# A change to a kernel

A Trainium2 kernel in raw Bass. Each change is traced through the code before it is run; then its result is given, and at the end why.

## The inputs

The reference program's inputs, by name, type and shape:

~~~text
x: float32 [16, 64, 256]
ctx_2048: float32 [16, 64, 256]
mask_BxS2_bk0: bool [16, 64]
g_xattn: float32 [2]
g_ffn: float32 [2]
L0_xattn_w: float32 [256]
L0_xattn_u: float32 [256]
L0_ffn_w_gate_up: float32 [2048, 256]
L0_ffn_w_proj: float32 [256, 1024]
L1_ffn_weight: float32 [256, 256]
L1_ffn_weight_scale: float32 []
L1_ffn_bias: float32 [256]
~~~

## The kernel

This version passes the check below. Parts that the changes do not touch are left out, as marked.

~~~python
from contextlib import ExitStack
import concourse.bass as bass
from concourse import mybir
from concourse.alu_op_type import AluOpType as ALU
ACT = mybir.ActivationFunctionType
AX_X = mybir.AxisListType.X
F32 = mybir.dt.float32
BF16 = mybir.dt.bfloat16
FP16 = mybir.dt.float16
U16 = mybir.dt.uint16
U32 = mybir.dt.uint32
U8 = mybir.dt.uint8
P = 128
LN_EPS = 1e-5
RMS_EPS = 2.0 ** -23
GROUP = 64
SCALE_MIN = 1e-8
WARM_FIRST = 4
WARM_FFN = 10
WARM_LAST = 2
BONUS_CAP = 60.0
FP8_MAX = 448.0
FP8_SCALE_MIN = 1e-7
FP8_LEAST_NORMAL = 2.0 ** -6
FP8_MAGIC = 1.5 * 2.0 ** 20
MASKED = 1e30
def gated_blocks(nc, x, ctx_in, mask, g_xattn, g_ffn, w_decay, u_bonus, w_gate_up, w_proj,
                 w_lin, w_lin_scale, b_lin, out):
    B, T, C = x.shape
    H = w_proj.shape[1]
    NTOK = B * T
    TILES = NTOK // P
    CHUNKS = 2
    TPC = TILES // CHUNKS
    CT = TPC * P
    BPC = B // CHUNKS
    CH = C // P
    HT = H // P
    RG = 4
    PAIRS = 6
    PARTS = [(0, TPC, 2), (TPC, 2, 7), (TPC + 2, 2, 6)]
    PART_UNITS = [(0, HT), (HT, HT // 2), (HT + HT // 2, HT // 2)]
    UNITS = 2 * HT
    XT_COUNT = (CH, CH + 1, CH + 2)
    XT_BANK = (3, 7)
    MIX_BANK = (2, 3, 7)
    MSQ_BANK = (2, 7, 4)
    LAST_PART_BANKS = (6, 4)
    BLOCKS = [(0, 1), (1, 2), (3, 2), (5, 2), (7, 1)]
    LAST_BANKS = [(0, 0, 2), (1, 2, 2), (2, 4, 2), (3, 6, 1), (7, 7, 1)]
    GU_PAIRS = 4
    ROW_PAIRS = 2
    WSUM_BANK = (6, 4, 6, 4, 6, 0)
    DEN_BANK = (0, 1)
    NUM_BANK = 2
    assert (C, T, H, CT) == (256, 64, 1024, 512)
    with ExitStack() as ctx:
        def sb(name, shape, dt=F32):
            return ctx.enter_context(nc.sbuf_tensor(name, shape, dt))
        def sem(name):
            return ctx.enter_context(nc.semaphore(name))
        ps = ctx.enter_context(nc.psum_tensor("ps", [P, 8, 512], F32))
        wgu_b = nc.dram_tensor("wgu_b", (2 * H, C), BF16)
        wp_b = nc.dram_tensor("wp_b", (C, H), BF16)
# ... lines 65 to 82 left out
        t_row = sb("t_row", [P, CT])
        wu_rows = sb("wu_rows", [2, C])
        guard_rows = sb("guard_rows", [P, C])
        b_row = sb("b_row", [1, C])
        bg_row = sb("bg_row", [1, C])
        bias_bc = sb("bias_bc", [P, C])
        g_row = sb("g_row", [1, 8])
        ones_row = sb("ones_row", [1, P])
        ones_row_b = sb("ones_row_b", [1, T], BF16)
        masked_bias = sb("masked_bias", [P, 1])
        wu_cols = ps[:, 6, 0:2 * CH].rearrange("p (c k) -> p k c", k=2)
        wcol, ucol = wu_cols[:, 0, :], wu_cols[:, 1, :]
        gate_cols, wls_col = ps[:, 1, 4:8], ps[:, 1, 8:9]
        mask_ps = ps[:, 7, :]
        guard = sb("guard", [P, CH])
        exp_in = sb("exp_in", [P, 2 * CH])
        exp_out = sb("exp_out", [P, 2 * CH])
        diag = sb("diag", [P, CH, P])
        decay, gain = exp_out[:, 0:CH], exp_out[:, CH:2 * CH]
        bonus = sb("bonus", [P, CH])
        tg = sb("tg", [P, 4])
        dec = sb("dec", [P, CH, BPC * (T + 1)])
        kv = sb("kv", [P, CHUNKS * CH, 2, BPC, T + 1])
        sums = sb("sums", [P, CHUNKS * CH, 2, BPC, T + 1])
        ratio = sb("ratio", [P, 2, CHUNKS * CH, CT])
# ... lines 108 to 136 left out
        E = sb("E", [P, TILES, P])
        wls = sb("wls", [P, 1])
        wls_tg = sb("wls_tg", [P, 1])
        wl = sb("wl", [P, CH, C])
# ... lines 141 to 152 left out
        ET = wp_raw[:, 0, :]
# ... lines 154 to 169 left out
        in_wlin = sem("in_wlin")
        in_w = sem("in_w")
        in_u = sem("in_u")
        in_gates = sem("in_gates")
        gates_ps = sem("gates_ps")
        diag_ready = sem("diag_ready")
        gv_ready = sem("gv_ready")
# ... lines 177 to 186 left out
        const_ready = sem("const_ready")
# ... lines 188 to 194 left out
        tg_ready = sem("tg_ready")
        guard_zero = sem("guard_zero")
        guard_row = sem("guard_row")
# ... lines 198 to 278 left out
        ROW_GROUPS = [0, 2, 1, 3]
        QUANT_ORDER = (0, 1, 4, 2, 3, 5)
        def gu_bank(n, up):
            return 4 + 2 * (n % 2) + up if n < HT else 4 + (2 * (n - HT) + up) % 3
        def part_of(n):
            return 0 if n < HT else 1 + (n - HT) // (HT // 2)
        def added(n):
            return n - HT - part_of(n) + 1
        def tiles_of(q):
            return slice(PARTS[q][0], PARTS[q][0] + PARTS[q][1])
        def cols_of(q):
            return slice(PARTS[q][0] * P, (PARTS[q][0] + PARTS[q][1]) * P)
        def by_half(a):
            return a.rearrange("p (c t) -> p c t", c=CH)
        def block_cols(k):
            first, n = BLOCKS[k]
            return slice(CH * first * P, CH * (first + n) * P)
        def block_tokens(k):
            first, n = BLOCKS[k]
            return slice(first * P, (first + n) * P)
        block = ctx.enter_context(nc.Block())
        @block.sync
        def _(sp):
            for q in range(2):
                sp.dma_start(xs[:, 2 * q:2 * q + 2, :], x_t[:, 2 * q:2 * q + 2, :]).then_inc(in_x[q], 16)
            sp.dma_start(ctx_sb[:, 0:TPC, :], ctx_t[:, 0:TPC, :]).then_inc(in_ctx[0], 16)
            sp.dma_start(xs[:, TPC:TILES, :], x_t[:, TPC:TILES, :]).then_inc(in_x[2], 16)
            sp.dma_start(wgu_raw[:, 0, :, :], wgu_t[ROW_GROUPS[0]]).then_inc(in_wgu[0], 16)
            sp.dma_start(ctx_sb[:, TPC:TILES, :], ctx_t[:, TPC:TILES, :]).then_inc(in_ctx[1], 16)
            sp.dma_start(wgu_raw[:, 1, :, :], wgu_t[ROW_GROUPS[1]]).then_inc(in_wgu[1], 16)
            sp.dma_start(wlin_raw[:, :, :], wlin_t).then_inc(in_wlin, 16)
            def projection_in(p):
                for ht in range(4 * (p - GU_PAIRS), 4 * (p - GU_PAIRS) + 4):
                    o = (ht % 4) * C
                    sp.dma_start(wT[:, p, o:o + C], wp_b[:, ht * P:(ht + 1) * P], transpose=True).then_inc(in_wT[p], 16)
            sp.wait_ge(wp_cast, 16)
            projection_in(GU_PAIRS)
            for p in range(ROW_PAIRS, GU_PAIRS):
                g = ROW_GROUPS[p]
                sp.wait_ge(wgu_cast[p - ROW_PAIRS], 16)
                for a in range(CH):
                    sp.dma_start(wT[:, p, a * 512:(a + 1) * 512], wgu_b[g * 512:(g + 1) * 512, a * P:(a + 1) * P],
                                 transpose=True).then_inc(in_wT[p], 16)
            projection_in(GU_PAIRS + 1)
            for k, (bank, first, n) in enumerate(LAST_BANKS):
                sp.wait_ge(fin_ready, k + 1)
                sp.dma_start(out_t[:, first:first + n, :], res[:, first:first + n, :]).then_inc(out_done, 16)
            sp.wait_ge(out_done, 16 * len(LAST_BANKS))
        @block.gpsimd
        def _(pool):
            own = [0]
            def link(ins):
                own[0] += 1
                ins.then_inc(own_p, 1)
                pool.wait_ge(own_p, own[0])
# ... lines 334 to 340 left out
            pool.iota(t_row[:, :], pattern=[[0, BPC], [-1, T]], base=0, channel_multiplier=0,
                      allow_small_or_imprecise_dtypes=True)
            pool.memset(ones_row_b[:, :], 1.0)
            pool.memset(ones_row[:, :], 1.0).then_inc(const_ready, 1)
            pool.memset(kv.rearrange("p k w b t -> p (k w b) t")[:, :, 0:1], 0.0).then_inc(edges_ready, 1)
            def power_and_shift(stage, first, n, count):
                tiles = slice(first, first + n)
                pool.wait_ge(mv_ready[stage], count)
                link(pool.tensor_scalar(ve[:, stage, tiles], mv[:, stage, tiles, 1], LN_EPS, 1.0, ALU.add, ALU.mult))
                link(pool.tensor_tensor(rstd[:, stage, tiles], ve[:, stage, tiles], minus_half[:, 0:n], ALU.pow))
                link(pool.tensor_scalar(nmean[:, tiles], mv[:, stage, tiles, 0], -1.0, 0.0, ALU.mult, ALU.add))
                pool.tensor_tensor(shift[:, tiles], nmean[:, tiles], rstd[:, stage, tiles],
                                   ALU.mult).then_inc(rstd_ready[stage], 1)
            def power(stage, first, n, count):
                tiles = slice(first, first + n)
                pool.wait_ge(mv_ready[stage], count)
                link(pool.tensor_scalar(ve[:, stage, tiles], mv[:, stage, tiles, 1], LN_EPS, 1.0, ALU.add, ALU.mult))
                pool.tensor_tensor(rstd[:, stage, tiles], ve[:, stage, tiles], minus_half[:, 0:n],
                                   ALU.pow).then_inc(rstd_ready[stage], 1)
            def add_bias(k, q):
                pool.wait_ge(xn_ready[3], q + 1)
                pool.tensor_tensor(res[:, 2 * k:2 * k + 2, :], res[:, 2 * k:2 * k + 2, :],
                                   bias_bc[:, :].unsqueeze(1).broadcast_to([P, 2, C]), ALU.add).then_inc(resb_ready, 1)
# ... lines 364 to 366 left out
            pool.memset(masked_bias[:, :], -MASKED).then_inc(edges_ready, 1)
            pool.memset(ones_col[:, :], 1.0)
            pool.memset(E[:, :, :], 0.0).then_inc(edges_ready, 1)
            pool.wait_ge(in_x[2], 16)
            pool.dma_start(wp_b[:, :], w_proj).then_inc(wp_cast, 16)
            for p in range(ROW_PAIRS, GU_PAIRS):
                g = ROW_GROUPS[p]
                pool.dma_start(wgu_b_rows[g], wgu_rows[g]).then_inc(wgu_cast[p - ROW_PAIRS], 16)
            pool.wait_ge(tg_ready, 1)
            pool.tensor_tensor(wls_tg[:, :], wls[:, :], tg[:, 3:4], ALU.mult).then_inc(wls_ready, 1)
            pool.wait_ge(in_bias, 16)
            pool.tensor_scalar(bg_row[:, :], b_row[:, :], tg[0:1, 3:4], 0.0, ALU.mult, ALU.add).then_inc(bias_ready, 1)
            power_and_shift(0, TPC, TPC, 2)
            power_and_shift(1, 0, TPC, 1)
            def sum_squares(n):
                q = part_of(n)
                first = PART_UNITS[q][0]
                pool.wait_ge(sq_ready, n + 1)
                if n == first + 1:
                    pool.tensor_tensor(sqsum[:, q - 1, :], squares[first % 4], squares[n % 4], ALU.add).then_inc(sqsum_ready, 1)
                else:
                    pool.wait_ge(sqsum_ready, added(n - 1))
                    pool.tensor_tensor(sqsum[:, q - 1, :], sqsum[:, q - 1, :], squares[n % 4], ALU.add).then_inc(sqsum_ready, 1)
            def rms_power(q):
                pool.wait_ge(msq_ready, q + 1)
                pool.tensor_tensor(rinv[:, tiles_of(q)], msq[:, tiles_of(q)], minus_half[:, 0:PARTS[q][1]],
                                   ALU.pow).then_inc(rinv_ready, 1)
            def part_power(stage, q):
                power(stage, PARTS[q][0], PARTS[q][1], q + 1)
# ... lines 396 to 399 left out
            for n in (HT + 1, HT + 2, HT + 3):
                sum_squares(n)
            rms_power(1)
            part_power(2, 1)
            sum_squares(HT + 5)
            part_power(3, 0)
            pool.wait_ge(bias_in, 1)
            part_power(3, 1)
            add_bias(2, 1)
            add_bias(3, 2)
        @block.scalar
        def _(act):
            act.preload_act_table_set("exp_and_others")
            act.dma_start(g_row[:, 0:2], g_xattn.rearrange("(a c) -> a c", a=1)).then_inc(in_gates, 16)
            act.dma_start(g_row[:, 2:4], g_ffn.rearrange("(a c) -> a c", a=1)).then_inc(in_gates, 16)
            act.dma_start(g_row[:, 4:5], w_lin_scale.rearrange("(a c) -> a c", a=1)).then_inc(in_gates, 16)
            act.dma_start(wu_rows[0:1, :], w_decay.rearrange("(a c) -> a c", a=1)).then_inc(in_w, 16)
            act.dma_start(wu_rows[1:2, :], u_bonus.rearrange("(a c) -> a c", a=1)).then_inc(in_u, 16)
            act.dma_start(m_row[:, :, :, :], mask_t).then_inc(in_mask, 16)
            act.dma_start(b_row[:, :], b_lin.rearrange("(a c) -> a c", a=1)).then_inc(in_bias, 16)
            act.wait_ge(gates_ps, 1)
            act.activation(wls[:, :], wls_col, ACT.Copy)
            act.activation(tg[:, :], gate_cols, ACT.Tanh).then_inc(tg_ready, 1)
            act.wait_ge(guard_zero, 1)
            act.wait_ge(in_w, 16)
            act.activation(guard_rows[0:1, :], wu_rows[0:1, :], ACT.Relu).then_inc(guard_row, 1)
            act.preload_act_table_set("natural_log_exp_and_others")
            def power_first():
                act.wait_ge(eps_ready, 1)
                act.wait_ge(mv_ready[0], 1)
                act.activation(log_first[:, :], mv[:, 0, 0:TPC, 1], ACT.Ln, bias=ln_eps[:, 0:1]).then_inc(log_ready, 1)
                act.wait_ge(log_ready, 1)
                act.activation(rstd[:, 0, 0:TPC], log_first[:, :], ACT.Exp, scale=-0.5).then_inc(rstd_ready[0], 1)
            def gain_diagonals():
                act.wait_ge(ident_ready, 1)
                act.wait_ge(decay_exp, 1)
                for c in range(CH):
                    ins = act.activation(diag[:, c, :], ident[:, :], ACT.Copy, scale=gain[:, c:c + 1])
                ins.then_inc(diag_ready, 1)
            def decays(c):
                act.wait_ge(dec_0, 2)
                act.wait_ge(decay_exp, 1)
                act.activation(dec[:, c, :], dec[:, c, :], ACT.Copy, scale=decay[:, c:c + 1]).then_inc(dec_ready, 1)
            def mask_bits():
                act.wait_ge(in_mask, 16)
                act.activation(mb_row.rearrange("a i s m -> a (i s m)"), m_row.rearrange("a i s m -> a (i s m)"),
                               ACT.Copy).then_inc(mask_row, 1)
            def front_value(h, c):
                act.wait_ge(vT_ready, CH * h + c + 1)
                bank = c if h else 2 + c
                act.activation(ctxT[:, c, h * CT:(h + 1) * CT], ps[:, bank, :], ACT.Copy).then_inc(ctxT_ready, 1)
            def front_key(k):
                act.wait_ge(kT_ready, k + 1)
                act.activation(kv[:, k, 0, :, 1:T + 1], ps[:, k % CH, :].rearrange("p (b t) -> p b t", t=T),
                               ACT.Exp).then_inc(G_ready, 1)
            def invert(k):
                if k < CH:
                    act.wait_ge(wkv_ps, (1, 3)[k])
                    act.activation(den[:, k, :], ps[:, DEN_BANK[k], :], ACT.Ln).then_inc(ln_den, 1)
                else:
                    act.wait_ge(den_ready, k - CH + 1)
                    act.activation(den[:, k, :], den[:, k, :], ACT.Ln).then_inc(ln_den, 1)
                act.wait_ge(ln_den, k + 1)
                act.activation(den[:, k, :], den[:, k, :], ACT.Exp, scale=-1.0).then_inc(inv_ready, 1)
            def ln_apply(stage, first, n, count):
                act.wait_ge(rstd_ready[stage], count)
                for i in range(first, first + n):
                    ins = act.activation(xn[:, i, :], res[:, i, :], ACT.Identity, scale=rstd[:, stage, i:i + 1],
                                         bias=shift[:, i:i + 1])
                ins.then_inc(xn_ready_act, 1)
            def weights_in(p):
                act.wait_ge(wT_ps, p + 1)
                act.activation(wT[:, p, :], ps[:, 4:6, :].rearrange("p a b -> p (a b)"), ACT.Copy).then_inc(wT_ready, 1)
            def scales_in(n):
                act.wait_ge(wsum_ps, n + 1)
                bank = WSUM_BANK[n]
                act.activation(wscale[:, QUANT_ORDER[n], :], ps[:, bank:bank + 2, :].rearrange("p a b -> p (a b)"), ACT.Copy,
                               scale=1.0 / GROUP).then_inc(wsc_raw, 1)
            def xn_high(g):
                act.wait_ge(xnT_ps, g + 1)
                if g < CH:
                    act.activation(xhi[:, 0, g, :], ps[:, 2 + g, :], ACT.Copy).then_inc(xhi_ready, 1)
                else:
                    o = (g - CH) * 2 * P
                    act.activation(xhi[:, 1, :, o:o + 2 * P], by_half(ps[:, XT_BANK[g - CH], :]), ACT.Copy).then_inc(xhi_ready, 1)
            def mask_in():
                act.wait_ge(edges_ready, 2)
                act.wait_ge(mask_ps_ready, 1)
                act.activation(mask_add.rearrange("p i m -> p (i m)"), mask_ps, ACT.Identity, scale=MASKED,
                               bias=masked_bias[:, 0:1]).then_inc(mask_ready, 1)
            def linear_weight():
                act.wait_ge(wlT_ps, 1)
                act.wait_ge(wls_ready, 1)
                act.activation(wl[:, :, :].rearrange("p c o -> p (c o)"), ps[:, 3, :], ACT.Copy, scale=wls_tg[:, 0:1])
                act.activation(wl_parts[:, 0, :, :].rearrange("p c o -> p (c o)"), ps[:, 3, :], ACT.Copy,
                               scale=wls_tg[:, 0:1]).then_inc(wl_f, 1)
            def bias_spread():
                act.wait_ge(bias_ps, 1)
                act.activation(bias_bc[:, :], ps[:, 2, 0:C], ACT.Copy).then_inc(bias_in, 1)
            power_first()
            act.wait_ge(cols_ready, 2)
            act.activation(exp_out[:, :], exp_in[:, :], ACT.Exp).then_inc(decay_exp, 1)
            decays(0)
            gain_diagonals()
            act.wait_ge(edges_ready, 1)
            front_key(0)
            front_value(0, 0)
            decays(1)
            front_key(1)
            front_value(0, 1)
            mask_bits()
            invert(0)
            invert(1)
            weights_in(0)
            mask_in()
            front_value(1, 0)
            front_value(1, 1)
            weights_in(1)
            scales_in(0)
            ln_apply(0, TPC, TPC, 2)
            scales_in(1)
            linear_weight()
            bias_spread()
            ln_apply(1, 0, TPC, 1)
            front_key(CH)
# ... lines 525 to 529 left out
            scales_in(4)
            act.preload_act_table_set("silu_and_others")
            def silu(n):
                act.wait_ge(gate_ps, n + 1)
                if n >= 2:
                    act.wait_ge(h_ready, n - 1)
                act.activation(sil[:, n % 2, :], ps[:, gu_bank(n, 0), :], ACT.Silu).then_inc(sil_ready, 1)
            def square(n):
                act.wait_ge(h_ready, n + 1)
                if 4 <= n < HT + 3:
                    act.wait_ge(sq_used, n - 3)
                elif n == HT + 3:
                    act.wait_ge(msq_ps, 1)
                elif n >= HT + 4:
                    act.wait_ge(sqsum_ready, added(HT + 3))
                act.activation(squares[n % 4], hidden[n // HT][:, n % HT, :], ACT.Square).then_inc(sq_ready, 1)
            def project_weight(a):
                act.wait_ge(wq_ready, QUANT_ORDER.index(GU_PAIRS + a) + 1)
                act.activation(wpf[:, a, :], wT[:, GU_PAIRS + a, :], ACT.Copy, scale=tg[:, 2:3]).then_inc(wpf_ready, 1)
            def linear_middle():
                act.wait_ge(wl_rest, 1)
                act.activation(wl_parts[:, 1, :, :], wl_res[:, 0, :, :], ACT.Copy).then_inc(wl_mid, 1)
            def q_in(q):
                first, n, bank = PARTS[q]
                if q == 0:
                    for c in range(CH):
                        act.wait_ge(qT_ps, c + 1)
                        act.activation(qT[:, c, cols_of(q)], ps[:, bank + c, :], ACT.Copy).then_inc(qT_ready, 1)
                elif q == 1:
                    act.wait_ge(qT_ps, XT_COUNT[q])
                    act.activation(qT[:, :, cols_of(q)], by_half(ps[:, bank, :]), ACT.Copy).then_inc(qT_ready, 1)
                else:
                    for i in range(n):
                        act.wait_ge(qT_ps, XT_COUNT[q] + i)
                        act.activation(qT[:, :, (first + i) * P:(first + i + 1) * P], by_half(ps[:, LAST_PART_BANKS[i], 0:CH * P]),
                                       ACT.Copy).then_inc(qT_ready, 1)
            def softmax_exp(q):
                act.wait_ge(scs_ready, q + 1)
                for s in range(2):
                    r = slice(64 * s, 64 * s + 64)
                    act.activation(E[r, tiles_of(q), 64 * s:64 * s + 64], scs[r, tiles_of(q), :], ACT.Exp).then_inc(E_ready, 1)
            def attn_in(q):
                first, n, bank = PARTS[q]
                act.wait_ge(ET_ps, q + 1)
                act.activation(ET[:, cols_of(q)], ps[:, bank + (q == 0), 0:n * P], ACT.Copy).then_inc(ET_ready, 1)
            def xn3_in(q, c=0):
                first, n, bank = PARTS[q]
                if q == 0:
                    act.wait_ge(xn3T_ps, c + 1)
                    act.activation(xn3T[:, c, cols_of(q)], ps[:, bank + c, :], ACT.Copy).then_inc(xn3T_ready, 1)
                else:
                    act.wait_ge(xn3T_ps, XT_COUNT[q])
                    act.activation(xn3T[:, :, cols_of(q)], by_half(ps[:, bank, :]), ACT.Copy).then_inc(xn3T_ready, 1)
            for n in range(UNITS):
                silu(n)
# ... lines 585 to 591 left out
                if n in (3, 6):
                    act.preload_act_table_set("natural_log_exp_and_others")
                    invert(1 + n // 3)
                    act.preload_act_table_set("silu_and_others")
                if n == 7:
                    xn_high(CH)
# ... lines 598 to 600 left out
                if n == HT + 3:
                    q_in(0)
                    square(n)
                    act.preload_act_table_set("natural_log_exp_and_others")
                    softmax_exp(0)
                    act.preload_act_table_set("silu_and_others")
                if n == HT + 4:
                    attn_in(0)
# ... lines 609 to 611 left out
            def rms_last():
                act.wait_ge(eps_ready, 1)
                act.wait_ge(msq_ps, 3)
                act.activation(log_msq[:, :], ps[:, MSQ_BANK[2], 0:PARTS[2][1]], ACT.Ln, scale=1.0 / H,
                               bias=rms_eps[:, 0:1]).then_inc(log_ready, 1)
                act.wait_ge(log_ready, 2)
                act.activation(rinv[:, tiles_of(2)], log_msq[:, :], ACT.Exp, scale=-0.5).then_inc(rinv_ready, 1)
            def power_last(stage):
                act.wait_ge(mv_ready[stage], 3)
                act.activation(log_var[:, stage - 2, :], mv[:, stage, tiles_of(2), 1], ACT.Ln,
                               bias=ln_eps[:, 0:1]).then_inc(log_ready, 1)
                act.wait_ge(log_ready, stage + 1)
                act.activation(rstd[:, stage, tiles_of(2)], log_var[:, stage - 2, :], ACT.Exp,
                               scale=-0.5).then_inc(rstd_ready[stage], 1)
            square(UNITS - 1)
            act.preload_act_table_set("natural_log_exp_and_others")
            rms_last()
            softmax_exp(1)
# ... lines 630 to 641 left out
            for k in range(1, len(BLOCKS)):
                act.activation(by_half(xqe[:, block_cols(k)]), xn3T[:, :, block_tokens(k)], ACT.Copy,
                               scale=finv[:, 0:1]).then_inc(xqb_ready, 1)
            for k, (bank, first, n) in enumerate(LAST_BANKS):
                act.wait_ge(lin_ps, k + 1)
                act.activation(res[:, first:first + n, :].rearrange("p i c -> p (i c)"), ps[:, bank, 0:n * C],
                               ACT.Copy).then_inc(fin_ready, 1)
        @block.tensor
        def _(pe):
            def spread_gates():
                pe.wait_ge(const_ready, 1)
                pe.wait_ge(in_gates, 48)
                pe.matmul(ps[:, 1, 4:9], ones_row[0:1, :], g_row[0:1, 0:5], start=True, stop=True).then_inc(gates_ps, 1)
            def spread_columns():
                pe.wait_ge(in_w, 16)
                pe.wait_ge(in_u, 16)
                for c in range(CH):
                    mm = pe.matmul(ps[:, 6, 2 * c:2 * c + 2], wu_rows[0:2, c * P:(c + 1) * P], ident[0:2, 0:2],
                                   start=True, stop=True)
                mm.then_inc(cols_ps, 1)
            def spread_mask():
                pe.wait_ge(mask_row, 1)
                for half in range(2):
                    mm = pe.matmul(ps[64 * half:64 * half + 64, 7, :], ones_row_b[0:1, :], mb_row[0:1, :, half, :],
                                   start=True, stop=True)
                mm.then_inc(mask_ps_ready, 1)
            def front_values(h, c):
                pe.wait_ge(in_ctx[h], 16)
                if h > 0:
                    pe.wait_ge(ln_den, c + 1)
                bank = c if h else 2 + c
                for i in range(TPC):
                    t = pe.transpose(ps[:, bank, i * P:(i + 1) * P],
                                     ctx_sb[:, h * TPC + i, c * P:(c + 1) * P], ident[:, :])
                t.then_inc(vT_ready, 1)
            def bonus_first(k, w):
                if w == 0:
                    pe.wait_ge(diag_ready, 1)
                    pe.wait_ge(G_ready, k + 1)
                else:
                    pe.wait_ge(gv_ready, 1)
                    pe.wait_ge(ctxT_ready, 1)
                bank = NUM_BANK if w else DEN_BANK[k]
                pe.matmul(ps[:, bank, :], diag[:, k, :], kv[:, k, w, :, 1:T + 1], start=True, stop=False, skip_group_check=True)
            def sums_added(k, w):
                pe.wait_ge(scan_ready, 2 * k + w + 1)
                bank = NUM_BANK if w else DEN_BANK[k]
                pe.matmul(ps[:, bank, :], ident[:, :], sums[:, k, w, :, 0:T], start=False, stop=True,
                          skip_group_check=True).then_inc(wkv_ps, 1)
            def decay_row(h, c):
                if h == 0:
                    if c == 0:
                        pe.wait_ge(guard_row, 1)
                    if c == 1:
                        pe.wait_ge(tg_ready, 1)
                else:
                    pe.wait_ge(ctxT_ready, CH * h + c + 1)
                pe.matmul(ps[:, c, :], guard_rows[:, c * P:(c + 1) * P], t_row[:, :],
                          start=True, stop=False, skip_group_check=True)
            def front_keys(h, c):
                if h == 0:
                    pe.wait_ge(xn_ready[0], 1)
                else:
                    pe.wait_ge(xn_ready_act, 1)
                for i in range(TPC):
                    mm = pe.matmul(ps[:, c, i * P:(i + 1) * P], xn[:, h * TPC + i, c * P:(c + 1) * P], ident[:, :],
                                   start=False, stop=(i == TPC - 1), skip_group_check=True)
                mm.then_inc(kT_ready, 1)
            def weight_transposes(p):
                pe.wait_ge(in_wgu[p], 16)
                if p > 0:
                    pe.wait_ge(wT_ready, p)
                for a in range(2):
                    for i in range(4):
                        t = pe.transpose(ps[:, 4 + a, i * P:(i + 1) * P], wgu_raw[:, p, i, a * P:(a + 1) * P], ident[:, :])
                t.then_inc(wT_ps, 1)
            def weight_sums(n):
                p = QUANT_ORDER[n]
                pe.wait_ge(wabs_ready, n + 1)
                bank = WSUM_BANK[n]
                if n == 0:
                    pe.wait_ge(mask_ready, 1)
                    pe.wait_ge(cols_ready, 2)
                if n >= 2:
                    pe.wait_ge(wsc_raw, n - 1)
                if n == PAIRS - 1:
                    pe.wait_ge(G_ready, CHUNKS * CH)
                for a in range(2):
                    mm = pe.matmul(ps[:, bank + a, :], group_ones[:, :], wabs[:, p, a * 512:(a + 1) * 512],
                                   start=True, stop=True)
                mm.then_inc(wsum_ps, 1)
            def spread_greatest():
                pe.wait_ge(amax_ready, 1)
                pe.transpose(ps[:, 4, 0:P], amax1[:, :].broadcast_to([P, P]), ident[:, :]).then_inc(aspread_ps, 1)
            def y_back(q):
                first, n, _ = PARTS[q]
# ... lines 738 to 754 left out
            def first_half_xT():
                pe.wait_ge(wl_f, 1)
                pe.wait_ge(bias_in, 1)
                pe.wait_ge(xn_ready_act, 2)
                for c in range(CH):
                    for i in range(TPC):
                        t = pe.transpose(ps[:, 2 + c, i * P:(i + 1) * P], xn[:, i, c * P:(c + 1) * P], ident[:, :])
                    t.then_inc(xnT_ps, 1)
            def second_half_xT(g):
                pe.wait_ge(res_ready[1], 2 + g)
                pe.wait_ge(xn_ready[1], 1 + g)
                for c in range(CH):
                    for i in range(2):
                        o = c * 2 * P + i * P
                        t = pe.transpose(ps[:, XT_BANK[g], o:o + P], xn[:, TPC + 2 * g + i, c * P:(c + 1) * P], ident[:, :])
                t.then_inc(xnT_ps, 1)
# ... lines 771 to 872 left out
            def square_sums(q, src, first, last):
                bank = MSQ_BANK[q]
                for i in range(2):
                    for o in (i * P, 2 * P + i * P):
                        mm = pe.matmul(ps[:, bank, i:i + 1], src[:, o:o + P], ones_col[:, :],
                                       start=(first and i == 0 and o == 0), stop=last, skip_group_check=True)
                if last:
                    mm.then_inc(msq_ps, 1)
            def sums_second():
                pe.wait_ge(sqsum_ready, added(HT + 3))
                square_sums(1, sqsum[:, 0, :], True, True)
            def sums_third():
                pe.wait_ge(h_ready, UNITS)
                pe.wait_ge(sq_folded, 1)
                for i in range(2):
                    mm = pe.matmul(ps[:, MSQ_BANK[2], i:i + 1], sqsum[:, 1, i * P:(i + 1) * P], ones_col[:, :],
                                   start=(i == 0), stop=True, skip_group_check=True)
                mm.then_inc(msq_ps, 1)
            def scores(q):
# ... lines 892 to 904 left out
            def probs_back(q):
                first, n, bank = PARTS[q]
                pe.wait_ge(E_ready, 2 * (q + 1))
                if q > 0:
                    pe.wait_ge(sc_read, q + 1)
                for i in range(n):
                    t = pe.transpose(ps[:, bank + (q == 0), i * P:(i + 1) * P], E[:, first + i, :], ident[:, :])
                t.then_inc(ET_ps, 1)
            def attend(q):
                first, n, bank = PARTS[q]
                pe.wait_ge(sc_read, q + 1)
                pe.wait_ge(ET_ready, q + 1)
                for i in range(n):
                    b, o = (LAST_PART_BANKS[i], 0) if q == 2 else (bank + i // 2, (i % 2) * C)
                    mm = pe.matmul(ps[:, b, o:o + C], ET[:, (first + i) * P:(first + i + 1) * P],
                                   ctx_sb[:, first + i, :], start=True, stop=True)
                    if q == 2 or i == n - 1:
                        mm.then_inc(att_ps, 1)
            def linear_weight():
                pe.wait_ge(in_wlin, 16)
                pe.wait_ge(res_ready[1], 1)
                for c in range(CH):
                    for o in range(2):
                        t = pe.transpose(ps[:, 3, c * C + o * P:c * C + (o + 1) * P],
                                         wlin_raw[:, o, c * P:(c + 1) * P], ident[:, :])
                t.then_inc(wlT_ps, 1)
            def bias_back():
                pe.wait_ge(bias_ready, 1)
                pe.wait_ge(res_ready[1], 1)
                pe.matmul(ps[:, 2, 0:C], ones_row[0:1, :], bg_row[0:1, :], start=True, stop=True).then_inc(bias_ps, 1)
            def residual_back(k):
                bank, first, n = LAST_BANKS[k]
                if first < TPC:
                    pe.wait_ge(res_ready[3], 1)
                else:
                    pe.wait_ge(resb_ready, first // 2 - 1)
                pe.matmul(ps[:, bank, 0:n * C], ident[:, :], res[:, first:first + n, :].rearrange("p i c -> p (i c)"),
                          start=(first >= TPC), stop=False, skip_group_check=True)
            def bias_to(k):
                pe.wait_ge(res_ready[2], 2 + k)
                for i in range(2):
                    pe.matmul(ps[:, k, i * C:(i + 1) * C], ident[:, :], bias_bc[:, :], start=(i == 0), stop=False,
                              skip_group_check=True)
            def dummies(n, bank):
                for _ in range(n):
                    pe.matmul(ps[:, bank, :], warm[:, 0:P], warm[:, 0:512], start=True, stop=True)
            def keep_warm(n, bank, data):
                for _ in range(n):
                    pe.matmul(ps[:, bank, :], group_ones[:, :], data[:, 0, 0:512], start=True, stop=True)
            pe.wait_ge(warm_ready, 1)
            dummies(WARM_FIRST, 7)
            pe.wait_ge(ident_ready, 1)
            spread_gates()
            spread_columns()
            decay_row(0, 0)
            front_keys(0, 0)
            front_values(0, 0)
            decay_row(0, 1)
            front_keys(0, 1)
            front_values(0, 1)
            bonus_first(0, 0)
            sums_added(0, 0)
            bonus_first(0, 1)
            bonus_first(1, 0)
            sums_added(0, 1)
            sums_added(1, 0)
            weight_transposes(0)
            spread_mask()
            front_values(1, 0)
            front_values(1, 1)
            y_back(0)
            weight_transposes(1)
            pe.wait_ge(group_ready, 1)
            weight_sums(0)
            decay_row(1, 0)
            decay_row(1, 1)
            weight_sums(1)
            linear_weight()
# ... lines 983 to 1081 left out
        def _(dve):
            own = [0]
            def step(ins):
                own[0] += 1
                ins.then_inc(own_v, 1)
                return own[0]
            def after(count):
                dve.wait_ge(own_v, count)
            def ln_stats(stage, first, n):
                last = None
                for i in range(first, first + n):
                    if stage == 0 and i % 2 == 0 and i <= TPC:
                        dve.wait_ge(in_x[i // 2], 16)
                    now = step(dve.bn_stats(stats[:, i, :], res[:, i, :]))
                    if i > first:
                        after(last)
                        step(dve.bn_aggr(mv[:, stage, i - 1, :], stats[:, i - 1, :]))
                    last = now
                after(last)
                dve.bn_aggr(mv[:, stage, first + n - 1, :], stats[:, first + n - 1, :]).then_inc(mv_ready[stage], 1)
            def ln_apply(stage, first, n, count):
                dve.wait_ge(mv_ready[stage], count)
                dve.wait_ge(rstd_ready[stage], count)
                for i in range(first, first + n):
                    ins = dve.tensor_scalar(xn[:, i, :], res[:, i, :], mv[:, stage, i, 0:1], rstd[:, stage, i:i + 1],
                                            ALU.subtract, ALU.mult)
                    if i == first + n - 1 or (stage == 2 and first == PARTS[2][0]):
                        ins.then_inc(xn_ready[stage], 1)
            def wkv(k):
                h, c = k // CH, k % CH
                v = ctxT[:, c, h * CT:(h + 1) * CT].rearrange("p (b t) -> p b t", t=T)
                def scan(w):
                    return dve.tensor_tensor_scan(sums[:, k, w, :, :].rearrange("p b t -> p (b t)"), dec[:, c, :],
                                                  kv[:, k, w, :, :].rearrange("p b t -> p (b t)"), 0.0, ALU.mult, ALU.add)
                def bonus_added(w):
                    return dve.scalar_tensor_tensor(out=ratio[:, w, k, :].rearrange("p (b t) -> p b t", t=T),
                                                    in0=kv[:, k, w, :, 1:T + 1], scalar=gain[:, c:c + 1],
                                                    in1=sums[:, k, w, :, 0:T], op0=ALU.mult, op1=ALU.add)
                dve.wait_ge(G_ready, k + 1)
                if k < CH:
                    dve.wait_ge(dec_ready, c + 1)
                scan(0).then_inc(scan_ready, 1)
                dve.wait_ge(ctxT_ready, k + 1)
                gv = step(dve.tensor_tensor(kv[:, k, 1, :, 1:T + 1], kv[:, k, 0, :, 1:T + 1], v, ALU.mult))
                if k >= CH:
                    dve.wait_ge(scan_ready, 2 * k + 1)
                    bonus_added(0).then_inc(den_ready, 1)
                after(gv)
                scan(1).then_inc(scan_ready, 1)
                dve.wait_ge(scan_ready, 2 * k + 2)
                bonus_added(1).then_inc(Rv_ready, 1)
            def wkv_first():
                v = ctxT[:, 0, 0:CT].rearrange("p (b t) -> p b t", t=T)
                def scan(w):
                    dve.tensor_tensor_scan(sums[:, 0, w, :, :].rearrange("p b t -> p (b t)"), dec[:, 0, :],
                                           kv[:, 0, w, :, :].rearrange("p b t -> p (b t)"), 0.0, ALU.mult,
                                           ALU.add).then_inc(scan_ready, 1)
                dve.wait_ge(G_ready, 1)
                dve.wait_ge(dec_ready, 1)
                scan(0)
                dve.wait_ge(ctxT_ready, 1)
                dve.tensor_tensor(kv[:, 0, 1, :, 1:T + 1], kv[:, 0, 0, :, 1:T + 1], v, ALU.mult).then_inc(gv_ready, 1)
                dve.wait_ge(gv_ready, 1)
                scan(1)
            def wkv_out(k):
                dve.wait_ge(inv_ready, k + 1)
                if k == 0:
                    dve.wait_ge(wkv_ps, 2)
                    num = ps[:, NUM_BANK, :]
                else:
                    dve.wait_ge(Rv_ready, k)
                    num = y[:, k, :]
                dve.tensor_tensor(y[:, k, :], num, den[:, k, :], ALU.mult).then_inc(y_ready, 1)
# ... lines 1155 to 1166 left out
            def mix_out(q):
                dve.wait_ge(tg_ready, 1)
                dve.wait_ge(yT_ready, 2 + q)
                residual(1, PARTS[q][0], PARTS[q][1], MIX_BANK[q], lambda i: tg[:, 0:1], q + 1)
            def weights_abs(n):
                p = QUANT_ORDER[n]
                if p < ROW_PAIRS:
                    dve.wait_ge(wT_ready, p + 1)
                else:
                    dve.wait_ge(in_wT[p], 32 if p < GU_PAIRS else 64)
                dve.tensor_scalar(wabs[:, p, :].bitcast(U16), wT[:, p, :].bitcast(U16), 0x7FFF, None,
                                  ALU.bitwise_and).then_inc(wabs_ready, 1)
            def quant(n):
                p, b = QUANT_ORDER[n], n % 2
                dve.wait_ge(wsc_raw, n + 1)
                after(step(dve.tensor_scalar(wscale[:, p, :], wscale[:, p, :], SCALE_MIN, None, ALU.max)))
                if n >= 2:
                    dve.wait_ge(wq_ready, n - 1)
                after(step(dve.tensor_tensor(wmask[:, b, :], wscale[:, p, :], wabs[:, p, :], ALU.subtract)))
                dve.tensor_tensor(wsign[:, b, :], wmask[:, b, :], wabs[:, p, :], ALU.is_lt)
                after(step(dve.tensor_tensor(wmask[:, b, :], wabs[:, p, :], wmask[:, b, :], ALU.add)))
                after(step(dve.tensor_tensor(wmask[:, b, :], wmask[:, b, :], wsign[:, b, :], ALU.mult)))
                dve.scalar_tensor_tensor(out=wT[:, p, :].bitcast(U32), in0=wT[:, p, :].bitcast(U32), scalar=sign_bits[:, 0:1],
                                         in1=wmask[:, b, :].bitcast(U32), op0=ALU.bitwise_and,
                                         op1=ALU.bitwise_or).then_inc(wq_ready, 1)
            def xn_low(g):
                dve.wait_ge(xhi_ready, g + 1)
                if g < CH:
                    dve.tensor_tensor(xlo[:, 0, g, :], ps[:, 2 + g, :], xhi[:, 0, g, :], ALU.subtract).then_inc(xlo_ready, 1)
                else:
                    o = (g - CH) * 2 * P
                    dve.tensor_tensor(xlo[:, 1, :, o:o + 2 * P], by_half(ps[:, XT_BANK[g - CH], :]), xhi[:, 1, :, o:o + 2 * P],
                                      ALU.subtract).then_inc(xlo_ready, 1)
            def ffn_mul(n):
                dve.wait_ge(sil_ready, n + 1)
                dve.wait_ge(up_ps, n + 1)
                dve.tensor_tensor(hidden[n // HT][:, n % HT, :], ps[:, gu_bank(n, 1), :], sil[:, n % 2, :],
                                  ALU.mult).then_inc(h_ready, 1)
            def mean_square(q):
                dve.wait_ge(msq_ps, q + 1)
                dve.tensor_scalar(msq[:, tiles_of(q)], ps[:, MSQ_BANK[q], 0:PARTS[q][1]], 1.0 / H, RMS_EPS, ALU.mult,
                                  ALU.add).then_inc(msq_ready, 1)
            def ffn_out(q):
                dve.wait_ge(rinv_ready, q + 1)
                dve.wait_ge(proj_ps, q + 1)
                residual(2, PARTS[q][0], PARTS[q][1], (0, 0, 1)[q], lambda i: rinv[:, i:i + 1], q + 1)
# ... lines 1213 to 1224 left out
            def softmax_out(q):
                tiles = tiles_of(q)
                dve.wait_ge(E_ready, 2 * (q + 1))
                after(step(dve.tensor_reduce(ssum[:, tiles], E[:, tiles, :], AX_X, ALU.add)))
                after(step(dve.reciprocal(sinv[:, tiles], ssum[:, tiles])))
                after(step(dve.scalar_tensor_tensor(out=scoef[:, tiles], in0=sinv[:, tiles], scalar=tg[:, 1:2],
                                                    in1=valid[:, tiles], op0=ALU.mult, op1=ALU.mult)))
            def attn_out(q):
                first, n, bank = PARTS[q]
                if q < 2:
                    dve.wait_ge(att_ps, q + 1)
                residual(3, first, n, bank if q < 2 else LAST_PART_BANKS, lambda i: scoef[:, i:i + 1], q + 1)
            def linear_rest():
                dve.wait_ge(wl_f, 1)
                dve.tensor_tensor(wl_res[:, 0, :, :], wl[:, :, :], wl_parts[:, 0, :, :], ALU.subtract).then_inc(wl_rest, 1)
            def linear_last():
                dve.wait_ge(wl_rest, 1)
                dve.wait_ge(wl_mid, 1)
                dve.tensor_tensor(wl_parts[:, 2, :, :], wl_res[:, 0, :, :], wl_parts[:, 1, :, :], ALU.subtract).then_inc(wl_ready, 1)
            def part_stats(stage, q):
                ln_stats(stage, PARTS[q][0], PARTS[q][1])
            def part_apply(stage, q):
                ln_apply(stage, PARTS[q][0], PARTS[q][1], q + 1)
            def squares_folded():
                dve.wait_ge(sqsum_ready, added(HT + 5))
                dve.wait_ge(sq_ready, UNITS - 1)
                after(step(dve.tensor_tensor(sqsum[:, 1, :], sqsum[:, 1, :], squares[(UNITS - 2) % 4], ALU.add)))
                dve.wait_ge(sq_ready, UNITS)
                after(step(dve.tensor_tensor(sqsum[:, 1, :], sqsum[:, 1, :], squares[(UNITS - 1) % 4], ALU.add)))
                dve.tensor_tensor(sqsum[:, 1, 0:2 * P], sqsum[:, 1, 0:2 * P], sqsum[:, 1, 2 * P:4 * P],
                                  ALU.add).then_inc(sq_folded, 1)
            def greatest(g):
                q = max(0, g - 1)
                first, n = 2 * g, 2
                dve.wait_ge(xn_ready[3], q + 1)
                return step(dve.tensor_reduce(amax[:, g:g + 1], xn[:, first:first + n, :].rearrange("p i c -> p (i c)"),
                                              AX_X, ALU.max, apply_absolute_value=True))
            dve.memset(sil[:, 1, 0:CT // 2], 0.0).then_inc(warm_ready, 1)
            dve.memset(guard_rows[:, :], 0.0).then_inc(guard_zero, 1)
# ... lines 1264 to 1270 left out
            last.then_inc(group_ready, 1)
            ln_stats(0, 0, TPC)
            dve.wait_ge(cols_ps, 1)
            n1 = step(dve.tensor_scalar(guard[:, :], wcol, 0.0, None, ALU.max))
            dve.tensor_scalar(exp_in[:, 0:CH], wcol, 0.0, None, ALU.min).then_inc(cols_ready, 1)
            after(n1)
            after(step(dve.tensor_tensor(bonus[:, :], ucol, guard[:, :], ALU.add)))
            dve.tensor_scalar(exp_in[:, CH:2 * CH], bonus[:, :], BONUS_CAP, -BONUS_CAP, ALU.min,
                              ALU.max).then_inc(cols_ready, 1)
            ln_apply(0, 0, TPC, 1)
            wkv_first()
            wkv(1)
            wkv_out(0)
            wkv_out(1)
            ln_stats(0, TPC, TPC)
            weights_abs(0)
            mix_out(0)
            weights_abs(1)
            ln_stats(1, 0, TPC)
            quant(0)
            weights_abs(2)
            weights_abs(3)
            quant(1)
            weights_abs(4)
            xn_low(0)
            xn_low(1)
            quant(2)
            for n in range(UNITS):
                ffn_mul(n)
                if n == 0:
                    weights_abs(5)
                if n == 1:
                    quant(3)
                if n == 2:
                    wkv(2)
                if n == 3:
                    quant(4)
                    wkv_out(2)
                    quant(5)
                if n == 5:
                    wkv(3)
                    wkv_out(3)
                if n == 6:
                    mix_out(1)
                    ln_stats(1, PARTS[1][0], 2)
                if n == 7:
                    part_apply(1, 1)
                    xn_low(CH)
                    mean_square(0)
                if n == 8:
                    ffn_out(0)
                    mix_out(2)
                    ln_stats(1, PARTS[2][0], 2)
                if n == 9:
                    part_stats(2, 0)
# ... lines 1326 to 1373 left out
            def exponent(k):
                if k == 0:
                    after(step(dve.tensor_scalar(by_half(xqe[:, block_cols(0)]), xn3T[:, :, block_tokens(0)], finv[:, 0:1], None,
                                                 ALU.mult)))
                else:
                    dve.wait_ge(xqb_ready, k)
                return step(dve.tensor_scalar(xqe[:, block_cols(k)].bitcast(U16), xqe[:, block_cols(k)].bitcast(U16), 0x7F80,
                                              None, ALU.bitwise_and))
            def rounder(k, e):
                after(e)
                return step(dve.tensor_scalar(xqm[:, block_cols(k)], xqe[:, block_cols(k)], FP8_LEAST_NORMAL, FP8_MAGIC,
                                              ALU.max, ALU.mult))
            def shifted(k, m):
                after(m)
                dve.scalar_tensor_tensor(out=by_half(xqt[:, block_cols(k)]), in0=xn3T[:, :, block_tokens(k)],
                                         scalar=finv[:, 0:1], in1=by_half(xqm[:, block_cols(k)]), op0=ALU.mult,
                                         op1=ALU.add).then_inc(xqt_ready, 1)
            def rounded(k):
                dve.wait_ge(xqt_ready, k + 1)
                dve.tensor_tensor(xq[:, :, block_tokens(k)], by_half(xqt[:, block_cols(k)]), by_half(xqm[:, block_cols(k)]),
                                  ALU.subtract).then_inc(xq_ready, 1)
# ... lines 1395 to 1407 left out
_INS = ['x', 'ctx_2048', 'mask_BxS2_bk0', 'g_xattn', 'g_ffn', 'L0_xattn_w', 'L0_xattn_u', 'L0_ffn_w_gate_up',
        'L0_ffn_w_proj', 'L1_ffn_weight', 'L1_ffn_weight_scale', 'L1_ffn_bias']
_OUTS = [((16, 64, 256), 'float32')]
def kernel(**inputs):
# ... lines 1412 to 1417 left out
    for name in _INS:
# ... lines 1419 to 1422 left out
        args.append(nc.dram_tensor(f"in_{name}_dram", a.shape, _mybir.dt.from_np(a.dtype), kind="ExternalInput").ap())
    for i, (shape, dtype) in enumerate(_OUTS):
        dt = _mybir.dt.from_np(_np.dtype(dtype))
        args.append(nc.dram_tensor(f"out_{i}_dram", shape, dt, kind="ExternalOutput").ap())
# ... lines 1427 to 1431 left out
~~~

## The check

Each version is built for the chip and then run in the instruction-level simulator with its race detector on. The run must end, and the outputs must be finite and agree with the reference within bounds. A version can fail by a data race, a semaphore race, a deadlock, NaN or inf, wrong values, a read of memory that it has not written, or a refusal by the build. The simulator fills memory that was never written with NaN and refuses most reads of bytes that still belong to an earlier tile. The race detector takes semaphore waits and drains, with what follows from them, as order. Queue order serves between TensorE's matmuls and transposes, except in the row-tile case below; on another engine it does not order a compute instruction's write after an earlier compute instruction's read, whatever the distance. It also counts as data races, when nothing orders them, two engines on one PSUM bank and 32-partition quadrant, reads included; two matmuls from different row tiles of one tiling mode into one bank and quadrant; and two Pool instructions in which different Q7 cores both read or both write the same 16 partitions, the cores being counted from each operand's start partition. A wait on an engine's compute instruction covers its earlier compute instructions. Most reads of SBUF or PSUM bytes last written under another tensor's name are refused, padding included.

## Change 1, to the kernel above

~~~diff
--- before.py
+++ after.py
@@ -15,7 +15,7 @@
 RMS_EPS = 2.0 ** -23
 GROUP = 64
 SCALE_MIN = 1e-8
-WARM_FIRST = 4
+WARM_FIRST = 5
 WARM_FFN = 10
 WARM_LAST = 2
 BONUS_CAP = 60.0
@@ -92,7 +92,7 @@
         masked_bias = sb("masked_bias", [P, 1])
         wu_cols = ps[:, 6, 0:2 * CH].rearrange("p (c k) -> p k c", k=2)
         wcol, ucol = wu_cols[:, 0, :], wu_cols[:, 1, :]
-        gate_cols, wls_col = ps[:, 1, 4:8], ps[:, 1, 8:9]
+        gate_cols, wls_col = ps[:, 6, 4:8], ps[:, 6, 8:9]
         mask_ps = ps[:, 7, :]
         guard = sb("guard", [P, CH])
         exp_in = sb("exp_in", [P, 2 * CH])
@@ -376,7 +376,7 @@
             pool.tensor_tensor(wls_tg[:, :], wls[:, :], tg[:, 3:4], ALU.mult).then_inc(wls_ready, 1)
             pool.wait_ge(in_bias, 16)
             pool.tensor_scalar(bg_row[:, :], b_row[:, :], tg[0:1, 3:4], 0.0, ALU.mult, ALU.add).then_inc(bias_ready, 1)
-            power_and_shift(0, TPC, TPC, 2)
+            power_and_shift(0, TPC, TPC, 3)
             power_and_shift(1, 0, TPC, 1)
             def sum_squares(n):
                 q = part_of(n)
@@ -409,21 +409,23 @@
             add_bias(3, 2)
         @block.scalar
         def _(act):
-            act.preload_act_table_set("exp_and_others")
+            act.preload_act_table_set("natural_log_exp_and_others")
+            act.dma_start(wu_rows[0:1, :], w_decay.rearrange("(a c) -> a c", a=1)).then_inc(in_w, 16)
+            act.dma_start(wu_rows[1:2, :], u_bonus.rearrange("(a c) -> a c", a=1)).then_inc(in_u, 16)
             act.dma_start(g_row[:, 0:2], g_xattn.rearrange("(a c) -> a c", a=1)).then_inc(in_gates, 16)
             act.dma_start(g_row[:, 2:4], g_ffn.rearrange("(a c) -> a c", a=1)).then_inc(in_gates, 16)
             act.dma_start(g_row[:, 4:5], w_lin_scale.rearrange("(a c) -> a c", a=1)).then_inc(in_gates, 16)
-            act.dma_start(wu_rows[0:1, :], w_decay.rearrange("(a c) -> a c", a=1)).then_inc(in_w, 16)
-            act.dma_start(wu_rows[1:2, :], u_bonus.rearrange("(a c) -> a c", a=1)).then_inc(in_u, 16)
             act.dma_start(m_row[:, :, :, :], mask_t).then_inc(in_mask, 16)
             act.dma_start(b_row[:, :], b_lin.rearrange("(a c) -> a c", a=1)).then_inc(in_bias, 16)
-            act.wait_ge(gates_ps, 1)
-            act.activation(wls[:, :], wls_col, ACT.Copy)
-            act.activation(tg[:, :], gate_cols, ACT.Tanh).then_inc(tg_ready, 1)
             act.wait_ge(guard_zero, 1)
             act.wait_ge(in_w, 16)
             act.activation(guard_rows[0:1, :], wu_rows[0:1, :], ACT.Relu).then_inc(guard_row, 1)
-            act.preload_act_table_set("natural_log_exp_and_others")
+            def gates():
+                act.preload_act_table_set("exp_and_others")
+                act.wait_ge(gates_ps, 1)
+                act.activation(wls[:, :], wls_col, ACT.Copy)
+                act.activation(tg[:, :], gate_cols, ACT.Tanh).then_inc(tg_ready, 1)
+                act.preload_act_table_set("natural_log_exp_and_others")
             def power_first():
                 act.wait_ge(eps_ready, 1)
                 act.wait_ge(mv_ready[0], 1)
@@ -509,6 +511,7 @@
             front_value(0, 1)
             mask_bits()
             invert(0)
+            gates()
             invert(1)
             weights_in(0)
             mask_in()
@@ -651,7 +654,7 @@
             def spread_gates():
                 pe.wait_ge(const_ready, 1)
                 pe.wait_ge(in_gates, 48)
-                pe.matmul(ps[:, 1, 4:9], ones_row[0:1, :], g_row[0:1, 0:5], start=True, stop=True).then_inc(gates_ps, 1)
+                pe.matmul(ps[:, 6, 4:9], ones_row[0:1, :], g_row[0:1, 0:5], start=True, stop=True).then_inc(gates_ps, 1)
             def spread_columns():
                 pe.wait_ge(in_w, 16)
                 pe.wait_ge(in_u, 16)
@@ -692,8 +695,6 @@
                 if h == 0:
                     if c == 0:
                         pe.wait_ge(guard_row, 1)
-                    if c == 1:
-                        pe.wait_ge(tg_ready, 1)
                 else:
                     pe.wait_ge(ctxT_ready, CH * h + c + 1)
                 pe.matmul(ps[:, c, :], guard_rows[:, c * P:(c + 1) * P], t_row[:, :],
@@ -722,6 +723,7 @@
                 if n == 0:
                     pe.wait_ge(mask_ready, 1)
                     pe.wait_ge(cols_ready, 2)
+                    pe.wait_ge(tg_ready, 1)
                 if n >= 2:
                     pe.wait_ge(wsc_raw, n - 1)
                 if n == PAIRS - 1:
@@ -954,14 +956,14 @@
             pe.wait_ge(warm_ready, 1)
             dummies(WARM_FIRST, 7)
             pe.wait_ge(ident_ready, 1)
-            spread_gates()
+            decay_row(0, 0)
             spread_columns()
-            decay_row(0, 0)
+            decay_row(0, 1)
             front_keys(0, 0)
             front_values(0, 0)
-            decay_row(0, 1)
             front_keys(0, 1)
             front_values(0, 1)
+            spread_gates()
             bonus_first(0, 0)
             sums_added(0, 0)
             bonus_first(0, 1)
@@ -1281,8 +1283,9 @@
             wkv_first()
             wkv(1)
             wkv_out(0)
+            ln_stats(0, TPC, 2)
             wkv_out(1)
-            ln_stats(0, TPC, TPC)
+            ln_stats(0, TPC + 2, 2)
             weights_abs(0)
             mix_out(0)
             weights_abs(1)
@@ -1295,10 +1298,9 @@
             xn_low(0)
             xn_low(1)
             quant(2)
+            weights_abs(5)
             for n in range(UNITS):
                 ffn_mul(n)
-                if n == 0:
-                    weights_abs(5)
                 if n == 1:
                     quant(3)
                 if n == 2:
~~~

### Trace

1. Hunks in order.
- `WARM_FIRST` 4→5: one more dummy matmul into PSUM bank 7.
- `gate_cols`, `wls_col`: bank 1 columns 4..8 become bank 6 columns 4..8.
- Pool `power_and_shift(0, TPC, TPC, 3)`: the wait on `mv_ready[0]` goes from 2 to 3.
- ACT head: the first table becomes natural_log_exp, the w/u DMAs go ahead of the gate DMAs, and the tanh and wls copies move into `gates()`.
- `gates()` is called between `invert(0)` and `invert(1)`.
- `spread_gates` writes bank 6 columns 4:9.
- `decay_row(0,1)` loses its `tg_ready` wait; `weight_sums(0)` gains one.
- PE order: `decay_row(0,0)`, `spread_columns`, `decay_row(0,1)`, keys and values, then `spread_gates`.
- DVE: the second-half `ln_stats` is split 2+2 around `wkv_out(1)`; `weights_abs(5)` moves before the FFN loop.

2. Dummies. Five matmuls write bank 7 after `warm_ready`. The next printed PE writer of bank 7 is `spread_mask`, on the same engine without row tiles, so queue order serves. Closed.

3. Bank 6 sharing. `spread_columns` writes columns 0..3, and DVE reads them in the two `wcol` instructions and in the `ucol` add. Can `spread_gates` write bank 6 while DVE reads it? `front_keys(0,0)` now precedes it with `pe.wait_ge(xn_ready[0], 1)`. That increment sits on the last instruction of DVE `ln_apply(0, 0, TPC, 1)`, which is issued after the three PSUM reads. A wait on an instruction covers earlier ones, so the reads are over. The `start=True` of the gates clears the bank's written bits, but columns 0..3 are finished and nothing accumulates on them.

4. ACT reading bank 6. `gates()` waits for `gates_ps` 1, then reads columns 8 and 4..7. The next printed PE write to bank 6 is `weight_sums(0)` (`WSUM_BANK[0]` = 6), which now has `pe.wait_ge(tg_ready, 1)`. The increment is on the tanh, the later of the two reads. `weight_transposes` uses banks 4 and 5 only. The body of `y_back` is partly left out and is not guessed at.

5. Bank 1. The old `tg_ready` wait in `decay_row(0,1)` protected the gate columns of bank 1 from the start matmul. The gates are gone from that bank and nothing printed touches it earlier. Banks 0 and 1 each hold one open group: decay row with start, then `front_keys` with start False. The zero region is per bank, so `decay_row(0,1)` does not clear the bits of bank 0. Dropping the wait is sound for the bank.

6. Operands of the moved `decay_row(0,0)`. It reads `guard_rows[:, 0:128]` and `t_row[:, :]`.
- `guard_rows`: DVE memset increments `guard_zero`; ACT waits for it and for `in_w` 16, writes row 0 and increments `guard_row`; PE waits for `guard_row` 1. Covered.
- `t_row`: written by `pool.iota(t_row[:, :], ...)`. That instruction carries no increment. The following Pool memsets end in `pool.memset(ones_row[:, :], 1.0).then_inc(const_ready, 1)`, and this is the increment that covers the iota.

7. Who waits for `const_ready` before the first read of `t_row`? Previously PE ran `spread_gates()` directly after the `ident_ready` wait, and its `pe.wait_ge(const_ready, 1)` stood ahead of `decay_row(0, 0)`. Now PE executes: wait `warm_ready` 1, five dummies, wait `ident_ready` 1, wait `guard_row` 1, then the matmul on `t_row`. `const_ready` is first waited for in `spread_gates`, after both first-half decay rows, the keys and the values.

8. Could another wait carry the Pool order?
- `warm_ready` is the first DVE memset, with no Pool dependence.
- `guard_row` comes from ACT, whose prior waits are `guard_zero` (DVE's second instruction) and `in_w` (a DMA issued by ACT). Neither leads to Pool.
- `in_w` and `in_u` in `spread_columns` are ACT DMAs, and come after the first read anyway.
- `ident_ready`: its increment is in omitted lines. The Pool lines between `link` and the iota are left out and are a natural place for the identity. An increment there precedes the iota and does not cover it. The omitted DVE lines after `guard_zero` are the other early place. Only a Pool increment after the iota, such as in the three omitted lines before `masked_bias`, would cover it. The old separate wait for `const_ready` straight after `ident_ready` suggests that the latter does not reach that far. This is the one unseen link.

9. Effect. The PE read of `t_row` and the Pool iota write have no printed order. In time the iota probably ends before the small `in_w` DMA (about 2 µs fixed cost) and the relu, so the values would likely be right, yet the detector takes only semaphores as order. `xn_ready[0]` is waited for only later and does not help.

10. `mv_ready[0]` counts. `ln_stats(0,0,TPC)` gives 1, `ln_stats(0,4,2)` gives 2, `ln_stats(0,6,2)` gives 3. Pool's wait for 3 covers tiles 4..7. Inside, i=4 waits for `in_x[2]`, whose DMA brings tiles 4..7; i=6 needs no further wait. `after(last)` still orders stats before aggr. ACT's and DVE's waits for 1 are unchanged, and one engine makes all the increments.

11. Does `gates()` close a cycle? `invert(0)` needs `wkv_ps` 1 from `sums_added(0,0)`, which PE reaches after `spread_gates`, whose waits are Pool's `const_ready` and three DMAs (48). `gates_ps` is then already raised. `invert(1)` needs `wkv_ps` 3, from PE and DVE scans that do not need tg. Pool's `tg_ready` wait delays only bias and power work; the casts were issued before it. `mask_in` and the PE `weight_sums(0)` waits come later in order. No cycle.

12. Tables. Relu runs under natural_log_exp; relu is filler in every set. Tanh is reached after the exp_and_others preload, and the log set is loaded again for `invert(1)`. Fine.

13. `weights_abs(5)` waits for `in_wT[5]` 64, supplied by four transposes that SP issues after waits on the Pool casts alone. None depends on `ffn_mul`. `wabs_ready` still reaches 6 in order.

14. Weighing. The bank 6 move, riskiest for collisions, closes at `pe.wait_ge(xn_ready[0], 1)` and `pe.wait_ge(tg_ready, 1)`. The open item is `t_row`: its only printed covering wait, `const_ready`, now stands after the first read. The forecast is a reported data race between Pool's iota and the PE matmul in `decay_row(0, 0)`, with the placement of the `ident_ready` increment as the remaining doubt.

Verdict before the run: it fails with a data race (chance of passing: 27 in 100).

### Result

The version failed with a data race.

~~~text
RaceCondition: Single-core race (core 0)
READ(t_row) without proper synchronization with prior op WRITE(t_row) which is Pool instruction #11, but this READ is only synchronized with Pool instructions through #7.
Prior Instruction I-96 :  PL Iota out=[dt.float32@t_row_set:[[512, 128], [1, 512]]] pattern=[[0, 8], [-1, 64]] base=0 channel_multiplier=0 
Current Instruction I-462 :  PE Matmult wait:S[guard_row]>=1 out=[dt.float32@ps_set:[[4096, 128], [1, 512]]] in=[dt.float32@t_row_set:[[512, 128], [1, 512]], dt.float32@guard_rows_set:[[256, 128], [1, 128]]] start_tensor_calc=True stop_tensor_calc=False tile_size=(128, 128) tile_position=(0, 0) 
~~~

## Trying a fix

Steps 6 to 9 found this. Pool instruction #11 is the `t_row` iota; PE's order stops at Pool #7. The reader is the matmul waiting on `guard_row` in `decay_row(0, 0)`, now ahead of `spread_gates()`. It needs the `const_ready` wait first, inside `decay_row`, keeping the new order.

~~~diff
--- before.py
+++ after.py
@@ -695,4 +695,5 @@
                 if h == 0:
                     if c == 0:
+                        pe.wait_ge(const_ready, 1)
                         pe.wait_ge(guard_row, 1)
                 else:
~~~

`const_ready` is raised by a Pool memset after the iota, so its wait covers the write for both first-half decay rows and for every later PE instruction. The printed Pool code before that memset waits for nothing from PE, so a cycle is unlikely, and the count stays 1. What remains is a second fault hidden by the early stop, in the bank 6 move or in `weights_abs(5)`; the printed waits cover both, but left-out lines leave some doubt. Chance of passing: 87 in 100.

The patched version passed the check.

The run confirms that the added wait orders the read of `t_row` after the iota; the patched version was not run on a chip. It cures the fault, and `decay_row(0, 0)` keeps its new place. The matmul now also waits for the two memsets behind the iota. The wait could equally stand directly before the `decay_row(0, 0)` call. The pass does not prove the bank 6 move, the counts or any other hunk alone.

## Why change 1 failed

The rule is the check's: between engines, order comes from semaphore waits and drains, with what follows from them. Step 9 leaves the drains out; none is printed between the iota and the read. The Trainium skill's architecture overview likewise says that engines run in parallel and synchronize only through semaphores, so a chip has the same hazard. Stale values there are possible, though the DMA and relu ahead of the read make them unlikely. Before the change, the wait inside `spread_gates()` stood ahead of both first-half decay rows and protected them.

The trace in hindsight. Steps 6 to 8 decided it: the right pair, and the wait lost through reordering.

Step 14 is false in "its only printed covering wait": the `kv` memset's `edges_ready` also follows the iota and reaches PE through `front_key(0)` and `G_ready`, but only in `bonus_first(0, 0)`, after the read. Step 6 passes over the same memset where it says that the Pool memsets end in the `ones_row` one. Step 11 is false in "delays only bias and power work": the `wls_tg` multiply and Pool's later `sum_squares` wait behind it too. Its finding of no cycle still fits the patched version's pass.

Step 8 is too narrow in "Only a Pool increment after the iota": an increment by another engine that had first waited on such a Pool increment would also cover it. Step 8 rested on the left-out increment of `ident_ready`; the message settles that no wait before the read reaches as far as the iota. The pass of the patched version supports the closures for bank 6 and the counts in the simulator only.

To carry over. When a matmul is moved ahead of a block that held a wait, list the waits of that block and check every operand of the moved instruction against them, including an operand whose writer carries no increment and is covered only by a later instruction's.
